# Start-up of the graph layer kernel: first x block loaded, split and multiplied in two column halves, with the first-layer weight loads reordered

A Trainium2 kernel in raw Bass, reviewed for correctness before it was run.

## The reference

~~~python
import numpy as np
import jax
import jax.numpy as jnp
def _softmax(x, axis=-1):
    return jax.nn.softmax(x, axis=axis)
def _gelu(x):
    return jax.nn.gelu(x, approximate=True)
def _silu(x):
    return jax.nn.silu(x)
def _sigmoid(x):
    return jax.nn.sigmoid(x)
def _layernorm(x, axis=-1, eps=1e-05):
    m = jnp.mean(x, axis=axis, keepdims=True)
    v = jnp.var(x, axis=axis, keepdims=True)
    return (x - m) / jnp.sqrt(v + eps)
def _scatter_add(tgt, idx, src, axis=0):
    return tgt.at[idx].add(src)
def _segment_sum(src, seg, n):
    return jax.ops.segment_sum(src, seg, n)
kernel_name = 'mk_adj_resnorm_d1_adj_r2_9e2533'
def setup_inputs(seed: int=0):
    np.random.seed(seed)
    _w = jnp.asarray
    def _rec_inputs():
        import jax
        import jax.numpy as jnp
        _gk = jax.random.key(seed)
        x = -0.0002928 + 1 * jax.random.normal(jax.random.fold_in(_gk, 1), (4096, 256), jnp.float32)
        _a = jax.random.bernoulli(jax.random.fold_in(_gk, 2), 0.00195312, (4096, 4096))
        _a = jnp.logical_or(_a, jnp.eye(4096, dtype=bool))
        _af = _a.astype(jnp.float32)
        _af = _af / jnp.maximum(_af.sum(-1, keepdims=True), 1.0)
        adj = _af
        return (x, adj)
    x, adj = _rec_inputs()
    def _L0_gnn_setup():
        import jax, jax.numpy as jnp
        import numpy as np
        N = 4096
        D = 256
        H = 256
        def _graph_conv(feats, adj, W, b):
            agg = adj @ feats
            cat = jnp.concatenate([feats, agg], axis=-1)
            return jax.nn.relu(jnp.einsum('nd,df->nf', cat, W) + b)
        key = jax.random.key(seed)
        k1, k2, k3, k4 = jax.random.split(key, 4)
        x = jax.random.normal(k1, (N, D), dtype=jnp.float32)
        adj = jax.random.uniform(k2, (N, N), dtype=jnp.float32)
        adj = adj / jnp.sum(adj, axis=-1, keepdims=True)
        lim1 = float(np.sqrt(6.0 / (2 * D + H)))
        lim2 = float(np.sqrt(6.0 / (2 * H + H)))
        W1 = jax.random.uniform(k3, (2 * D, H), dtype=jnp.float32, minval=-lim1, maxval=lim1)
        W2 = jax.random.uniform(k4, (2 * H, H), dtype=jnp.float32, minval=-lim2, maxval=lim2)
        b1 = jnp.zeros((H,), dtype=jnp.float32)
        b2 = jnp.zeros((H,), dtype=jnp.float32)
        return {'x': x, 'adj': adj, 'W1': W1, 'b1': b1, 'W2': W2, 'b2': b2}
    _L0_gnn_all = _L0_gnn_setup()
    _L0_gnn_in = {k: v for k, v in _L0_gnn_all.items() if k in ('W1', 'b1', 'W2', 'b2')}
    del _L0_gnn_all
    return {'x': x, 'adj': adj, 'L0_gnn_W1': _L0_gnn_in['W1'], 'L0_gnn_b1': _L0_gnn_in['b1'], 'L0_gnn_W2': _L0_gnn_in['W2'], 'L0_gnn_b2': _L0_gnn_in['b2']}
def reference(x, adj, L0_gnn_W1, L0_gnn_b1, L0_gnn_W2, L0_gnn_b2):
    import jax
    import jax.numpy as jnp
    def _L0_gnn_ref(x, adj, W1, b1, W2, b2):
        import jax, jax.numpy as jnp
        import numpy as np
        N = 4096
        D = 256
        H = 256
        def _graph_conv(feats, adj, W, b):
            agg = adj @ feats
            cat = jnp.concatenate([feats, agg], axis=-1)
            return jax.nn.relu(jnp.einsum('nd,df->nf', cat, W) + b)
        h = _graph_conv(x, adj, W1, b1)
        out = jax.nn.relu(_graph_conv(h, adj, W2, b2) + h)
        return out
    x = _layernorm(x + _L0_gnn_ref(x, adj, L0_gnn_W1, L0_gnn_b1, L0_gnn_W2, L0_gnn_b2), axis=-1)
    return x
_drawn_inputs = setup_inputs
def setup_inputs(seed=0):
    import zlib
    import numpy as np
    out = dict(_drawn_inputs(seed))
    spreads = {'L0_gnn_b1': (0.0, 0.1), 'L0_gnn_b2': (0.0, 0.1)}
    factors = {}
    for name, (base, spread) in spreads.items():
        noise = np.random.default_rng([zlib.crc32(name.encode()), seed]).standard_normal(out[name].shape)
        drawn = base * np.exp(spread * noise) if base else spread * noise
        out[name] = jnp.asarray(drawn.astype(out[name].dtype))
    for name, factor in factors.items():
        out[name] = (out[name] * factor).astype(out[name].dtype)
    return out
~~~

## The kernel before

This version passed the check below.

~~~python
from contextlib import ExitStack
import concourse.bass as bass
from concourse import mybir
F32 = mybir.dt.float32
F32R = mybir.dt.float32r
ALU = mybir.AluOpType
ACT = mybir.ActivationFunctionType
P = 128
BLOCK = 512
CK = 2
EPS = 1e-5
def graph_resnorm_kernel(nc, adj_t, x_t, w1, w2, b1, b2, ident, h_t, out):
    BLOCKS, CHUNKS = adj_t.shape[:2]
    KT = CHUNKS * CK
    HALVES = x_t.shape[2]
    D = HALVES * P
    TILES = BLOCK // P
    PAIR = TILES // 2
    RING = 4
    assert HALVES * BLOCK == CK * BLOCK and CHUNKS % RING == 0 and BLOCKS % RING == 0
    CPB = CHUNKS // BLOCKS
    EVAC_AT = RING - 2
    ROWS_AT = 4
    SELF_AT = 11
    STORE_AT = 9
    with ExitStack() as ctx:
        def sb(name, shape, dt=F32, where=ctx):
            return where.enter_context(nc.sbuf_tensor(name, shape, dt))
        def sem(name):
            return ctx.enter_context(nc.semaphore(name))
        raw = [sb(f"raw{i}", [P, CK, BLOCK]) for i in range(RING)]
        chunk_hi = [sb(f"chunk_hi{i}", [P, CK, BLOCK], F32R) for i in range(RING)]
        chunk_lo = [sb(f"chunk_lo{i}", [P, CK, BLOCK], F32R) for i in range(RING)]
        w_raw = sb("w_raw", [P, HALVES, D])
        w_hi = [sb(f"w_hi{i}", [P, HALVES, D], F32R) for i in range(2)]
        w_lo = [sb(f"w_lo{i}", [P, HALVES, D], F32R) for i in range(2)]
        feat_raw = sb("feat_raw", [P, HALVES, BLOCK])
        feat_hi = sb("feat_hi", [P, HALVES, BLOCK], F32R)
        feat_lo = sb("feat_lo", [P, HALVES, BLOCK], F32R)
        act_t = sb("act_t", [P, HALVES, BLOCK])
        bias1 = sb("bias1", [P, HALVES])
        bias2 = sb("bias2", [P, HALVES])
        identity = sb("identity", [P, P])
        stats = sb("stats", [P, TILES, 6])
        mean = sb("mean", [P, TILES])
        diff = sb("diff", [P, TILES])
        spread = sb("spread", [P, TILES])
        var_eps = sb("var_eps", [P, TILES])
        minus_half = sb("minus_half", [P, TILES])
        rstd = sb("rstd", [P, TILES])
        shift = sb("shift", [P, TILES])
        z_hi = sb("z_hi", [P, KT, D], F32R)
        z_lo = sb("z_lo", [P, KT, D], F32R)
        with ExitStack() as first:
            y_hi = sb("y_hi", [P, KT, D], F32R, first)
            y_lo = sb("y_lo", [P, KT, D], F32R, first)
        res_h = sb("res_h", [P, HALVES, BLOCK])
        res_x = sb("res_x", [P, HALVES, BLOCK])
        norm = [sb(f"norm{pair}", [P, PAIR, D]) for pair in range(2)]
        acc = ctx.enter_context(nc.psum_tensor("acc", [P, HALVES, BLOCK], F32))
        rows = [ctx.enter_context(nc.psum_tensor(f"rows{i}", [P, TILES, D], F32)) for i in range(2)]
        raw_landed = [sem(f"raw_landed{i}") for i in range(RING)]
        const_landed = sem("const_landed")
        w_landed = sem("w_landed")
        feat_landed = sem("feat_landed")
        res_landed = sem("res_landed")
        h_stored = sem("h_stored")
        out_stored = [sem(f"out_stored{pair}") for pair in range(2)]
        hi_ready = sem("hi_ready")
        lo_ready = sem("lo_ready")
        chunk_used = sem("chunk_used")
        w_hi_ready = sem("w_hi_ready")
        w_lo_ready = sem("w_lo_ready")
        feat_hi_ready = sem("feat_hi_ready")
        feat_lo_ready = sem("feat_lo_ready")
        feat_used = sem("feat_used")
        y_hi_ready = sem("y_hi_ready")
        y_lo_ready = sem("y_lo_ready")
        z_hi_ready = sem("z_hi_ready")
        z_lo_ready = sem("z_lo_ready")
        half_done = sem("half_done")
        act_ready = sem("act_ready")
        sum_ready = sem("sum_ready")
        resid_ready = sem("resid_ready")
        turned = sem("turned")
        stats_ready = sem("stats_ready")
        pair_ready = sem("pair_ready")
        mean_ready = sem("mean_ready")
        eps_ready = sem("eps_ready")
        minus_half_ready = sem("minus_half_ready")
        rstd_ready = sem("rstd_ready")
        shift_ready = sem("shift_ready")
        norm_ready = [sem(f"norm_ready{pair}") for pair in range(2)]
        def chunks_before(layer, b):
            return BLOCKS + layer * BLOCKS * CHUNKS + b * CHUNKS
        def blocks_before(layer, b):
            return layer * BLOCKS + b
        def self_split(layer, b):
            return 2 * b if layer == 0 else 2 * BLOCKS + b
        def h_split(b):
            return 2 * b + 1
        block = ctx.enter_context(nc.Block())
        @block.sync
        def _(sp):
            def load_chunk(src, slot, n):
                if not isinstance(n, int) or n >= RING:
                    sp.wait_ge(lo_ready, n - RING + 1)
                sp.dma_start(raw[slot][:], src).then_inc(raw_landed[slot], 16)
            def load_weights(w, part, n):
                if n:
                    sp.wait_ge(w_lo_ready, n)
                sp.dma_start(w_raw[:], w[part]).then_inc(w_landed, 16)
            def load_feats(layer, b, first):
                if layer == 0 and not first:
                    sp.wait_ge(feat_lo_ready, self_split(0, b) - 1)
                if layer == 1 and first:
                    sp.wait_ge(feat_lo_ready, self_split(1, 0) - 1)
                    sp.wait_ge(h_stored, 16 * (BLOCKS - 1))
                if layer == 1 and not first:
                    sp.wait_ge(feat_lo_ready, self_split(1, b))
                src = x_t if layer == 0 else h_t
                sp.dma_start(feat_raw[:], src[b]).then_inc(feat_landed, 16)
            def store_h(b):
                sp.wait_ge(act_ready, HALVES * (b + 1))
                sp.dma_start(h_t[b], act_t[:]).then_inc(h_stored, 16)
            def load_residuals(b):
                sp.dma_start(res_h[:], h_t[b]).then_inc(res_landed, 16)
                sp.dma_start(res_x[:], x_t[b]).then_inc(res_landed, 16)
            def store_rows(b):
                for pair in range(2):
                    sp.wait_ge(norm_ready[pair], b + 1)
                    sp.dma_start(out[b, pair], norm[pair][:]).then_inc(out_stored[pair], 16)
            def load_block(layer, b, first=False):
                for c in range(CHUNKS):
                    load_chunk(adj_t[b, c], c % RING,
                               chunks_before(layer, b) + c)
                    if c == 0:
                        load_feats(layer, b, first)
                    if c == STORE_AT and layer == 0 and not first:
                        store_h(b - 1)
                    if c == STORE_AT and layer == 1 and first:
                        store_h(BLOCKS - 1)
                        sp.wait_ge(h_stored, 16 * BLOCKS)
                        sp.wait_ge(chunk_used, chunks_before(1, 0))
                        load_residuals(0)
                    if c == STORE_AT and layer == 1 and not first:
                        sp.wait_ge(resid_ready, HALVES * b)
                        load_residuals(b)
                    if c == CHUNKS - 3 and layer == 1 and not first:
                        store_rows(b - 1)
            for b in range(BLOCKS):
                load_chunk(x_t[b], b % RING, b)
                if b == 0:
                    load_weights(w1, 1, 0)
                if b == 1:
                    load_weights(w1, 0, 1)
                if b == 3:
                    sp.dma_start(bias1[:], b1).then_inc(const_landed, 16)
                    sp.dma_start(bias2[:], b2).then_inc(const_landed, 16)
                    sp.dma_start(identity[:], ident).then_inc(const_landed, 16)
            load_weights(w2, 1, 2)
            load_block(0, 0, first=True)
            with sp.Fori(1, BLOCKS) as b:
                load_block(0, b)
            load_weights(w2, 0, 3)
            load_block(1, 0, first=True)
            with sp.Fori(1, BLOCKS) as b:
                load_block(1, b)
            store_rows(BLOCKS - 1)
            for pair in range(2):
                sp.wait_ge(out_stored[pair], 16 * BLOCKS)
        @block.scalar
        def _(act):
            def chunk_high(c, n):
                act.wait_ge(raw_landed[c % RING], fills(n, c))
                if not isinstance(n, int) or n >= RING:
                    act.wait_ge(chunk_used, n - RING + 1)
                nc.scalar.activation(chunk_hi[c % RING][:], raw[c % RING][:],
                                     ACT.Copy).then_inc(hi_ready, 1)
            def fills(n, c):
                return n // RING * 16 + 16 if isinstance(n, int) else (n - c) * (16 // RING) + c // RING * 16 + 16
            def weights_high(n):
                act.wait_ge(w_landed, 16 * (n + 1))
                if n == 2:
                    act.wait_ge(chunk_used, BLOCKS)
                if n == 3:
                    act.wait_ge(feat_used, self_split(0, BLOCKS - 1) + 1)
                nc.scalar.activation(w_hi[n % 2][:], w_raw[:], ACT.Copy).then_inc(w_hi_ready, 1)
            def y_high(b):
                act.wait_ge(chunk_used, b + 1)
                nc.scalar.activation(y_hi[:, b * TILES:(b + 1) * TILES, :], rows[b % 2][:],
                                     ACT.Copy).then_inc(y_hi_ready, 1)
            def z_high(b):
                act.wait_ge(feat_used, h_split(b) + 1)
                nc.scalar.activation(z_hi[:, bass.ds(b * TILES, TILES), :], rows[0][:],
                                     ACT.Copy).then_inc(z_hi_ready, 1)
            def feat_high(src, n):
                if not isinstance(n, int) or n:
                    act.wait_ge(feat_used, n)
                nc.scalar.activation(feat_hi[:], src, ACT.Copy).then_inc(feat_hi_ready, 1)
            def self_high(layer, b):
                act.wait_ge(feat_landed, 16 * (blocks_before(layer, b) + 1))
                feat_high(feat_raw[:], self_split(layer, b))
            def evacuate(layer, b):
                bias = (bias1, bias2)[layer]
                for half in range(HALVES):
                    if half == 0:
                        act.wait_ge(half_done, blocks_before(layer, b) + 1)
                    else:
                        act.wait_ge(chunk_used, chunks_before(layer, b) + CHUNKS)
                    nc.scalar.activation(act_t[:, half, :], acc[:, half, :], ACT.Relu,
                                         bias=bias[:, half:half + 1]).then_inc(act_ready, 1)
            def h_high(b):
                act.wait_ge(act_ready, HALVES * (b + 1))
                feat_high(act_t[:], h_split(b))
            def normalize(b):
                act.wait_ge(shift_ready, b + 1)
                for j in range(PAIR):
                    at = slice(PAIR + j, PAIR + j + 1)
                    last = nc.scalar.activation(norm[1][:, j, :], rows[1][:, PAIR + j, :],
                                                ACT.Identity, bias=shift[:, at], scale=rstd[:, at])
                last.then_inc(norm_ready[1], 1)
            def split_block(layer, b, first=False):
                of_h = (b - 1 if layer == 0 else BLOCKS - 1) if first == (layer == 1) else None
                for c in range(CHUNKS):
                    if layer == 0 and first and c < RING:
                        y_high(BLOCKS - RING + c)
                    chunk_high(c, chunks_before(layer, b) + c)
                    if layer == 0 and first and c == RING:
                        weights_high(2)
                    if of_h is not None and c == EVAC_AT:
                        evacuate(0, of_h)
                    if of_h is not None and c == EVAC_AT + 1:
                        h_high(of_h)
                    if of_h is not None and c == ROWS_AT + RING + 1:
                        z_high(of_h)
                    if layer == 1 and not first and c == EVAC_AT:
                        evacuate(1, b - 1)
                    if layer == 1 and not first and c == ROWS_AT + RING + 3:
                        normalize(b - 1)
                    if layer == 1 and first and c == SELF_AT - 2:
                        weights_high(3)
                    if c == SELF_AT - 1:
                        self_high(layer, b)
                act_t_free(layer, b, first)
            def act_t_free(layer, b, first):
                if layer == 0 and not first:
                    act.wait_ge(h_stored, 16 * b)
                if layer == 1 and first:
                    act.wait_ge(h_stored, 16 * BLOCKS)
                if layer == 1 and not first:
                    act.wait_ge(turned, 2 * b)
                    act.wait_ge(out_stored[1], 16 * b)
            for b in range(BLOCKS):
                if b >= RING:
                    y_high(b - RING)
                chunk_high(b, b)
                if b == 0:
                    weights_high(0)
                if b == 2:
                    weights_high(1)
            act.wait_ge(const_landed, 48)
            split_block(0, 0, first=True)
            with act.Fori(1, BLOCKS) as b:
                split_block(0, b)
            split_block(1, 0, first=True)
            with act.Fori(1, BLOCKS) as b:
                split_block(1, b)
            evacuate(1, BLOCKS - 1)
            normalize(BLOCKS - 1)
        @block.vector
        def _(dve):
            def low(out_lo, src, hi):
                return nc.vector.tensor_tensor(out=out_lo, in0=src, in1=hi.bitcast(F32),
                                               op=ALU.subtract)
            def chunk_low(c, n):
                dve.wait_ge(hi_ready, n + 1)
                low(chunk_lo[c % RING][:], raw[c % RING][:], chunk_hi[c % RING][:]).then_inc(lo_ready, 1)
            def weights_low(n):
                dve.wait_ge(w_hi_ready, n + 1)
                low(w_lo[n % 2][:], w_raw[:], w_hi[n % 2][:]).then_inc(w_lo_ready, 1)
            def y_low(b):
                dve.wait_ge(y_hi_ready, b + 1)
                at = slice(b * TILES, (b + 1) * TILES)
                low(y_lo[:, at, :], rows[b % 2][:], y_hi[:, at, :]).then_inc(y_lo_ready, 1)
            def z_low(b):
                dve.wait_ge(z_hi_ready, b + 1)
                at = bass.ds(b * TILES, TILES)
                low(z_lo[:, at, :], rows[0][:], z_hi[:, at, :]).then_inc(z_lo_ready, 1)
            def feat_low(src, n):
                dve.wait_ge(feat_hi_ready, n + 1)
                low(feat_lo[:], src, feat_hi[:]).then_inc(feat_lo_ready, 1)
            def residuals(b):
                dve.wait_ge(res_landed, 2 * 16 * (b + 1))
                for half in range(HALVES):
                    dve.wait_ge(act_ready, HALVES * blocks_before(1, b) + half + 1)
                    nc.vector.tensor_tensor(out=act_t[:, half, :], in0=act_t[:, half, :],
                                            in1=res_h[:, half, :], op=ALU.add).then_inc(sum_ready, 1)
                    dve.wait_ge(sum_ready, HALVES * b + half + 1)
                    nc.vector.scalar_tensor_tensor(out=act_t[:, half, :], in0=act_t[:, half, :],
                                                   scalar=0.0, in1=res_x[:, half, :], op0=ALU.max,
                                                   op1=ALU.add).then_inc(resid_ready, 1)
            def normalize(b):
                for j in range(TILES):
                    if j % PAIR == 0:
                        dve.wait_ge(turned, 2 * b + j // PAIR + 1)
                    nc.vector.bn_stats(stats[:, j, :], rows[1][:, j, :]).then_inc(stats_ready, 1)
                dve.wait_ge(stats_ready, TILES * (b + 1))
                nc.vector.tensor_tensor(out=mean[:], in0=stats[:, :, 1], in1=stats[:, :, 4],
                                        op=ALU.add).then_inc(pair_ready, 1)
                nc.vector.tensor_tensor(out=diff[:], in0=stats[:, :, 1], in1=stats[:, :, 4],
                                        op=ALU.subtract).then_inc(pair_ready, 1)
                nc.vector.scalar_tensor_tensor(out=spread[:], in0=stats[:, :, 2], scalar=EPS * D,
                                               in1=stats[:, :, 5], op0=ALU.add,
                                               op1=ALU.add).then_inc(pair_ready, 1)
                dve.wait_ge(pair_ready, 3 * (b + 1))
                nc.vector.tensor_scalar(mean[:], mean[:], 0.5, None, ALU.mult).then_inc(mean_ready, 1)
                nc.vector.scalar_tensor_tensor(out=diff[:], in0=diff[:], scalar=0.25, in1=diff[:],
                                               op0=ALU.mult, op1=ALU.mult).then_inc(mean_ready, 1)
                dve.wait_ge(mean_ready, 2 * (b + 1))
                nc.vector.scalar_tensor_tensor(out=var_eps[:], in0=spread[:], scalar=1.0 / D,
                                               in1=diff[:], op0=ALU.mult,
                                               op1=ALU.add).then_inc(eps_ready, 1)
                dve.wait_ge(rstd_ready, b + 1)
                nc.vector.scalar_tensor_tensor(out=shift[:], in0=mean[:], scalar=-1.0, in1=rstd[:],
                                               op0=ALU.mult, op1=ALU.mult).then_inc(shift_ready, 1)
                for j in range(PAIR):
                    last = nc.vector.tensor_scalar(norm[0][:, j, :], rows[1][:, j, :],
                                                   mean[:, j:j + 1], rstd[:, j:j + 1],
                                                   ALU.subtract, ALU.mult)
                last.then_inc(norm_ready[0], 1)
            def split_block(layer, b, first=False):
                of_h = (b - 1 if layer == 0 else BLOCKS - 1) if first == (layer == 1) else None
                for c in range(CHUNKS):
                    if layer == 0 and first and c < RING:
                        y_low(BLOCKS - RING + c)
                    chunk_low(c, chunks_before(layer, b) + c)
                    if layer == 0 and first and c == RING:
                        weights_low(2)
                    if of_h is not None and c == EVAC_AT + 1:
                        feat_low(act_t[:], h_split(of_h))
                    if of_h is not None and c == ROWS_AT + RING + 1:
                        z_low(of_h)
                    if layer == 1 and not first and c == EVAC_AT + 1:
                        residuals(b - 1)
                    if layer == 1 and not first and c == ROWS_AT + RING + 1:
                        normalize(b - 1)
                    if layer == 1 and first and c == SELF_AT - 2:
                        weights_low(3)
                    if c == SELF_AT - 1:
                        feat_low(feat_raw[:], self_split(layer, b))
                if layer == 1 and not first:
                    dve.wait_ge(out_stored[0], 16 * b)
            for b in range(BLOCKS):
                if b >= RING:
                    y_low(b - RING)
                chunk_low(b, b)
                if b == 0:
                    weights_low(0)
                if b == 2:
                    weights_low(1)
            split_block(0, 0, first=True)
            with dve.Fori(1, BLOCKS) as b:
                split_block(0, b)
            split_block(1, 0, first=True)
            with dve.Fori(1, BLOCKS) as b:
                split_block(1, b)
            residuals(BLOCKS - 1)
            normalize(BLOCKS - 1)
        @block.gpsimd
        def _(pool):
            nc.gpsimd.memset(minus_half[:], -0.5).then_inc(minus_half_ready, 1)
            pool.wait_ge(minus_half_ready, 1)
            with pool.Fori(0, BLOCKS) as b:
                pool.wait_ge(eps_ready, b + 1)
                nc.gpsimd.tensor_tensor(out=rstd[:], in0=var_eps[:], in1=minus_half[:],
                                        op=ALU.pow).then_inc(rstd_ready, 1)
        @block.tensor
        def _(pe):
            def product(dst, stationary, moving, start, stop):
                (sh, sl), (mh, ml) = stationary, moving
                nc.tensor.matmul(dst, sh, mh, start=start, stop=False)
                nc.tensor.matmul(dst, sh, ml, start=False, stop=False)
                return nc.tensor.matmul(dst, sl, mh, start=False, stop=stop)
            def row_products(dst, hi, lo):
                for j in range(TILES):
                    n = slice(j * P, (j + 1) * P)
                    for f in range(HALVES):
                        last = product(dst[:, j, :], (hi[:, f, n], lo[:, f, n]),
                                       (w_hi[0][:, f, :], w_lo[0][:, f, :]),
                                       f == 0, f == HALVES - 1)
                return last
            def make_y(b):
                pe.wait_ge(lo_ready, b + 1)
                if b >= 2:
                    pe.wait_ge(y_lo_ready, b - 1)
                row_products(rows[b % 2], chunk_hi[b % RING], chunk_lo[b % RING])\
                    .then_inc(chunk_used, 1)
            def make_z(b):
                pe.wait_ge(feat_lo_ready, h_split(b) + 1)
                row_products(rows[0], feat_hi, feat_lo).then_inc(feat_used, 1)
            def self_term(layer, b):
                pe.wait_ge(feat_lo_ready, self_split(layer, b) + 1)
                for half in range(HALVES):
                    g = slice(half * P, (half + 1) * P)
                    for f in range(HALVES):
                        last = product(acc[:, half, :], (w_hi[1][:, f, g], w_lo[1][:, f, g]),
                                       (feat_hi[:, f, :], feat_lo[:, f, :]), False, False)
                last.then_inc(feat_used, 1)
            def aggregate(layer, b, c):
                v_hi, v_lo = ((y_hi, y_lo), (z_hi, z_lo))[layer]
                pe.wait_ge(lo_ready, chunks_before(layer, b) + c + 1)
                for half in range(HALVES):
                    if c == 0 and not (layer == 0 and isinstance(b, int)):
                        pe.wait_ge(act_ready, HALVES * (blocks_before(layer, b) - 1) + half + 1)
                    g = slice(half * P, (half + 1) * P)
                    for j in range(CK):
                        k = c * CK + j
                        last = product(acc[:, half, :], (v_hi[:, k, g], v_lo[:, k, g]),
                                       (chunk_hi[c % RING][:, j, :], chunk_lo[c % RING][:, j, :]),
                                       k == 0, k == KT - 1)
                    if c == CHUNKS - 1 and half == 0:
                        last.then_inc(half_done, 1)
                last.then_inc(chunk_used, 1)
            def turn(b):
                for half in range(HALVES):
                    pe.wait_ge(resid_ready, HALVES * b + half + 1)
                    for j in range(TILES):
                        last = nc.tensor.transpose(rows[1][:, j, half * P:(half + 1) * P],
                                                   act_t[:, half, j * P:(j + 1) * P], identity[:])
                        if half == HALVES - 1 and j % PAIR == PAIR - 1:
                            last.then_inc(turned, 1)
            def block_products(layer, b, first=False):
                of_h = (b - 1 if layer == 0 else BLOCKS - 1) if first == (layer == 1) else None
                for c in range(CHUNKS):
                    if first and layer == 0 and c % CPB == 0:
                        pe.wait_ge(y_lo_ready, c // CPB + 1)
                    if first and layer == 1 and c == 0:
                        pe.wait_ge(z_lo_ready, BLOCKS - 1)
                    if first and layer == 1 and c == CHUNKS - CPB:
                        pe.wait_ge(z_lo_ready, BLOCKS)
                    aggregate(layer, b, c)
                    if c == ROWS_AT and of_h is not None:
                        if layer == 0:
                            pe.wait_ge(w_lo_ready, 3)
                        make_z(of_h)
                    if c == ROWS_AT and layer == 1 and not first:
                        turn(b - 1)
                    if c == SELF_AT:
                        if first:
                            pe.wait_ge(w_lo_ready, 2 * (layer + 1))
                        self_term(layer, b)
                if layer == 0 and first:
                    pe.wait_ge(y_lo_ready, BLOCKS)
                if layer == 0 and not first:
                    pe.wait_ge(z_lo_ready, b)
                if layer == 1 and not first:
                    pe.wait_ge(norm_ready[0], b)
                    pe.wait_ge(norm_ready[1], b)
            pe.wait_ge(w_lo_ready, 1)
            for b in range(BLOCKS):
                make_y(b)
            block_products(0, 0, first=True)
            with pe.Fori(1, BLOCKS) as b:
                block_products(0, b)
            block_products(1, 0, first=True)
            pe.wait_ge(const_landed, 48)
            with pe.Fori(1, BLOCKS) as b:
                block_products(1, b)
            turn(BLOCKS - 1)
def kernel(x, adj, L0_gnn_W1, L0_gnn_b1, L0_gnn_W2, L0_gnn_b2):
    import numpy as np
    import concourse.bacc as bacc
    from concourse.bass_utils import run_bass_kernel_spmd
    n, d = x.shape
    blocks, kt, halves = n // BLOCK, n // P, d // P
    ready = np.ascontiguousarray
    def weights(w):
        return ready(np.asarray(w).reshape(2, halves, P, d).transpose(0, 2, 1, 3))
    arrays = {
        "adj_t": ready(np.asarray(adj).reshape(blocks, BLOCK, kt // CK, CK, P)
                       .transpose(0, 2, 4, 3, 1)),
        "x_t": ready(np.asarray(x).reshape(blocks, BLOCK, halves, P).transpose(0, 3, 2, 1)),
        "w1": weights(L0_gnn_W1),
        "w2": weights(L0_gnn_W2),
        "b1": ready(np.asarray(L0_gnn_b1).reshape(halves, P).T),
        "b2": ready(np.asarray(L0_gnn_b2).reshape(halves, P).T),
        "ident": np.eye(P, dtype=np.float32),
    }
    nc = bacc.Bacc("TRN2", target_bir_lowering=False, num_devices=1)
    ins = {name: nc.dram_tensor(name, a.shape, F32, kind="ExternalInput").ap()
           for name, a in arrays.items()}
    h_t = nc.dram_tensor("h_t", arrays["x_t"].shape, F32).ap()
    out = nc.dram_tensor("out", (blocks, 2, P, BLOCK // P // 2, d), F32, kind="ExternalOutput").ap()
    graph_resnorm_kernel(nc, h_t=h_t, out=out, **ins)
    got = run_bass_kernel_spmd(nc, [arrays], core_ids=[0]).results[0]["out"]
    return ready(got.transpose(0, 1, 3, 2, 4).reshape(n, d))
~~~

## The change

The change shortens the time before TensorE issues its first product. The first x block is loaded in two column halves, HEAD and REST, with the neighbour half of W1 queued between them, so that rounding, low-part subtraction and the first two row tiles can begin once half the block has landed. The self half of W1 is needed only later, so its load moves behind the first four x blocks and its split moves to the trip after them. Arithmetic and steady-state loops stay as they were.

~~~diff
--- before.py
+++ after.py
@@ -18,8 +18,9 @@
     PAIR = TILES // 2
     RING = 4
     assert HALVES * BLOCK == CK * BLOCK and CHUNKS % RING == 0 and BLOCKS % RING == 0
     CPB = CHUNKS // BLOCKS
+    HEAD, REST = slice(0, PAIR * P), slice(PAIR * P, BLOCK)
     EVAC_AT = RING - 2
     ROWS_AT = 4
     SELF_AT = 11
     STORE_AT = 9
@@ -59,8 +60,11 @@
         norm = [sb(f"norm{pair}", [P, PAIR, D]) for pair in range(2)]
         acc = ctx.enter_context(nc.psum_tensor("acc", [P, HALVES, BLOCK], F32))
         rows = [ctx.enter_context(nc.psum_tensor(f"rows{i}", [P, TILES, D], F32)) for i in range(2)]
         raw_landed = [sem(f"raw_landed{i}") for i in range(RING)]
+        head_landed = sem("head_landed")
+        head_hi_ready = sem("head_hi_ready")
+        head_lo_ready = sem("head_lo_ready")
         const_landed = sem("const_landed")
         w_landed = sem("w_landed")
         feat_landed = sem("feat_landed")
         res_landed = sem("res_landed")
@@ -147,15 +151,15 @@
                         sp.wait_ge(resid_ready, HALVES * b)
                         load_residuals(b)
                     if c == CHUNKS - 3 and layer == 1 and not first:
                         store_rows(b - 1)
-            for b in range(BLOCKS):
+            sp.dma_start(raw[0][:, :, HEAD], x_t[0, :, :, HEAD]).then_inc(head_landed, 16)
+            load_weights(w1, 1, 0)
+            sp.dma_start(raw[0][:, :, REST], x_t[0, :, :, REST]).then_inc(raw_landed[0], 16)
+            for b in range(1, BLOCKS):
                 load_chunk(x_t[b], b % RING, b)
-                if b == 0:
-                    load_weights(w1, 1, 0)
-                if b == 1:
+                if b == 3:
                     load_weights(w1, 0, 1)
-                if b == 3:
                     sp.dma_start(bias1[:], b1).then_inc(const_landed, 16)
                     sp.dma_start(bias2[:], b2).then_inc(const_landed, 16)
                     sp.dma_start(identity[:], ident).then_inc(const_landed, 16)
             load_weights(w2, 1, 2)
@@ -250,15 +254,20 @@
                     act.wait_ge(h_stored, 16 * BLOCKS)
                 if layer == 1 and not first:
                     act.wait_ge(turned, 2 * b)
                     act.wait_ge(out_stored[1], 16 * b)
-            for b in range(BLOCKS):
+            act.wait_ge(head_landed, 16)
+            nc.scalar.activation(chunk_hi[0][:, :, HEAD], raw[0][:, :, HEAD],
+                                 ACT.Copy).then_inc(head_hi_ready, 1)
+            weights_high(0)
+            act.wait_ge(raw_landed[0], 16)
+            nc.scalar.activation(chunk_hi[0][:, :, REST], raw[0][:, :, REST],
+                                 ACT.Copy).then_inc(hi_ready, 1)
+            for b in range(1, BLOCKS):
                 if b >= RING:
                     y_high(b - RING)
                 chunk_high(b, b)
-                if b == 0:
-                    weights_high(0)
-                if b == 2:
+                if b == RING:
                     weights_high(1)
             act.wait_ge(const_landed, 48)
             split_block(0, 0, first=True)
             with act.Fori(1, BLOCKS) as b:
@@ -350,15 +359,20 @@
                     if c == SELF_AT - 1:
                         feat_low(feat_raw[:], self_split(layer, b))
                 if layer == 1 and not first:
                     dve.wait_ge(out_stored[0], 16 * b)
-            for b in range(BLOCKS):
+            dve.wait_ge(head_hi_ready, 1)
+            low(chunk_lo[0][:, :, HEAD], raw[0][:, :, HEAD],
+                chunk_hi[0][:, :, HEAD]).then_inc(head_lo_ready, 1)
+            weights_low(0)
+            dve.wait_ge(hi_ready, 1)
+            low(chunk_lo[0][:, :, REST], raw[0][:, :, REST],
+                chunk_hi[0][:, :, REST]).then_inc(lo_ready, 1)
+            for b in range(1, BLOCKS):
                 if b >= RING:
                     y_low(b - RING)
                 chunk_low(b, b)
-                if b == 0:
-                    weights_low(0)
-                if b == 2:
+                if b == RING:
                     weights_low(1)
             split_block(0, 0, first=True)
             with dve.Fori(1, BLOCKS) as b:
                 split_block(0, b)
@@ -381,10 +395,10 @@
                 (sh, sl), (mh, ml) = stationary, moving
                 nc.tensor.matmul(dst, sh, mh, start=start, stop=False)
                 nc.tensor.matmul(dst, sh, ml, start=False, stop=False)
                 return nc.tensor.matmul(dst, sl, mh, start=False, stop=stop)
-            def row_products(dst, hi, lo):
-                for j in range(TILES):
+            def row_products(dst, hi, lo, tiles=range(TILES)):
+                for j in tiles:
                     n = slice(j * P, (j + 1) * P)
                     for f in range(HALVES):
                         last = product(dst[:, j, :], (hi[:, f, n], lo[:, f, n]),
                                        (w_hi[0][:, f, :], w_lo[0][:, f, :]),
@@ -456,10 +470,15 @@
                     pe.wait_ge(z_lo_ready, b)
                 if layer == 1 and not first:
                     pe.wait_ge(norm_ready[0], b)
                     pe.wait_ge(norm_ready[1], b)
+            pe.wait_ge(head_lo_ready, 1)
             pe.wait_ge(w_lo_ready, 1)
-            for b in range(BLOCKS):
+            row_products(rows[0], chunk_hi[0], chunk_lo[0], range(PAIR))
+            pe.wait_ge(lo_ready, 1)
+            row_products(rows[0], chunk_hi[0], chunk_lo[0], range(PAIR, TILES))\
+                .then_inc(chunk_used, 1)
+            for b in range(1, BLOCKS):
                 make_y(b)
             block_products(0, 0, first=True)
             with pe.Fori(1, BLOCKS) as b:
                 block_products(0, b)
~~~

## The check

The check is the build for the chip, then a run in the instruction-level simulator with its race detector on. The run must end, and the outputs must be finite and agree with the reference within bounds. The ways it can end:

A. it passes
B. a data race: two accesses to the same memory (SBUF, PSUM or DRAM) that nothing orders, a PSUM bank conflict among them
C. a semaphore race: a wait that different increments can meet, or an increment or clear that is not ordered with a wait and can change what the wait sees
D. deadlock or hang: instructions wait on each other for ever, whether the build finds the cycle, the simulator stops, or the run times out
E. NaN or inf turns up in an output or on the way
F. wrong values: finite, but they differ from the reference by more than the check allows
G. a read of memory that was never written or still holds another tile's data, or an access out of bounds
H. the build refuses the kernel: no space, an operand or instruction that the hardware rules do not allow, or a check of the builder such as low-precision accumulation
I. the chip stops the program with an error

## The review, before the run

Sizes: BLOCKS 8, CHUNKS 16, RING 4, TILES 4, PAIR 2, HALVES = CK = 2. HEAD is columns 0–255 and REST is 256–511. Row tiles 0 and 1 read `n` up to 256, so `range(PAIR)` reads only HEAD columns.

**Two halves of slot 0 in flight (least trusted).** ACT reads `raw[0][:, :, HEAD]` while the REST DMA may still be landing. DVE subtracts HEAD while ACT may be writing REST of `chunk_hi[0]`. PE reads HEAD while DVE writes REST of `chunk_lo[0]`. Within a partition HEAD is bytes 0–1023 and 2048–3071; REST is 1024–2047 and 3072–4095. They interleave but share no byte. Only a detector that compares bounding ranges would report a race, since 0–3071 and 1024–4095 overlap as ranges.

Each half has its own chain:
- HEAD: `head_landed` 16, `head_hi_ready` 1, `head_lo_ready` 1, then PE.
- REST: `raw_landed[0]` 16, `hi_ready` 1, `lo_ready` 1, then PE before `range(PAIR, TILES)`.

**Reuse of slot 0.**
- The chunk 4 load waits for `lo_ready` >= 1, posted by the REST subtraction. The HEAD subtraction is earlier on the same in-order engine, and it waited for ACT's HEAD read. Both readers of both halves are therefore finished. The passing version already relied on in-order completion, for example `last.then_inc(norm_ready[0], 1)`.
- `chunk_high(4)` waits for `chunk_used` >= 1, which only the second `row_products` call posts; the HEAD products precede it on PE.
- `chunk_low(4)` waits for `hi_ready` >= 5, which follows that wait.

**Counts.**
- `raw_landed[0]` gets 16 from REST and 16 from chunk 4. `fills(4, 4)` is 32, and HEAD does not disturb it because it has its own semaphore.
- `hi_ready`, `lo_ready` and `chunk_used` each still gain one for block 0 and eight over the prologue, so `chunks_before` holds.
- Each new semaphore is incremented once and waited on once. Chunk 4 cannot meet the first wait on `raw_landed[0]`, because it is issued after `lo_ready` >= 1.

**Weights.**
- W1 part 0 overwrites `w_raw` after `w_lo_ready` >= 1, so both readers of part 1 are done.
- `weights_high(1)` waits for `w_landed` >= 32. The second load is issued only after the first was consumed, so increments cannot mix.
- W2 part 1 waits for `w_lo_ready` >= 2. Overwriting `w_hi[0]` still waits for `chunk_used` >= 8.
- The first `self_term` waits for `w_lo_ready` >= 2, so the later split of part 0 is covered. ACT and DVE both place it at `b == RING`.

**Deadlock.**
- SP issues HEAD, weights, REST and blocks 1–3 without waiting. Its first wait, `w_lo_ready` >= 1, needs only HEAD and the weights.
- ACT and DVE both work in the order HEAD, weights, REST.
- At b = 4, ACT's `y_high(0)` needs `chunk_used` 1, which needs only block 0 and the first weights.
- `weights_high(1)` needs a load SP issued before block 4. SP's later wait for `w_lo_ready` 2 is met in DVE's trip 4, whose inputs SP has already issued. There is no cycle.

**PSUM.** `rows[0]` spans two banks: tiles 0 and 1 in the first, tiles 2 and 3 in the second. Each tile's group of six matmuls finishes before the next `start`, as before. ACT reads after `chunk_used` 1, and `make_y(2)` waits for `y_lo_ready` 1.

**Build and layout.** `x_t[0, :, :, HEAD]` and `raw[0][:, :, HEAD]` are both [128, 2, 256] fp32 with 1 KiB inner runs. The same-size bitcast of a strided view keeps a unit inner step. All operands start at partition 0. No SBUF is added, and three semaphores fit well inside the 256 named on the Trainium skill page "Trainium Kernel Development and Optimization".

**Uninitialised reads and numerics.** PE touches REST only after `lo_ready` 1. The products, their order within each tile and the rounding are unchanged.

Chances: A 93%, B 3%, C 1%, D 1%, E 0.3%, F 0.5%, G 0.4%, H 0.7%, I 0.1%.

Forecast: A.

## The result

The version passed the check.

## Which parts matter

Each of these was run through the same check:

- the change without its part at lines 254 to 254 (from `for b in range(BLOCKS):`) of the kernel before: deadlocked ("DeadlockException: Deadlock detected! / simulate(): machine quiescent with 19 timeline(s) still parked — deadlock: /   core 0 I-1289: parked on SemWait { wait: SyncWait { sync_type: semaphore, id: 134, ant_name: Some("eps_ready"), wait_mode: sem_ge_reg, wait_value: None, wait_reg: Some("Pool_tmp_1286") }, receive_overhead_ns: 35 }")
- the change without its part at lines 258 to 354 (from `if b == 0:`) of the kernel before: deadlocked ("DeadlockException: Deadlock detected! / simulate(): machine quiescent with 21 timeline(s) still parked — deadlock: /   core 0 I-1289: parked on SemWait { wait: SyncWait { sync_type: semaphore, id: 134, ant_name: Some("eps_ready"), wait_mode: sem_ge_reg, wait_value: None, wait_reg: Some("Pool_tmp_1286") }, receive_overhead_ns: 35 }")

## Why

**Two halves of slot 0.** `HEAD` is columns 0–255 and `REST` is 256–511, so no byte is shared. Each half has its own chain.
- HEAD: `head_landed`, `head_hi_ready`, `head_lo_ready`, then `pe.wait_ge(head_lo_ready, 1)`.
- REST: `raw_landed[0]`, `hi_ready`, `lo_ready`, then `pe.wait_ge(lo_ready, 1)` before `range(PAIR, TILES)`.

One alternative would be to wait only on `raw_landed[0]` for the whole block. The Trainium skill page "DMA: Bandwidth & Descriptors" says that sharing a queue is no substitute for waiting on a DMA's own completion semaphore, and the version waits for each half on its own. That alternative alone was not run.

The pass, with the race detector on, shows that it does not object to accesses to these interleaved halves that nothing orders.

**Reuse of slot 0.** Chunk 4's load waits for `lo_ready` >= 1. The REST subtraction posts it, and it follows the HEAD subtraction on DVE. That one in turn followed ACT's HEAD read, through `dve.wait_ge(head_hi_ready, 1)`. Posting `lo_ready` from HEAD instead would let chunk 4 overwrite REST too early (not run).

**Counts.** Block 0 still adds exactly one to `hi_ready`, `lo_ready` and `chunk_used`, so `chunks_before` stays right. HEAD's DMA increments a separate semaphore, so `fills(4, 4)` = 32 still means that chunk 4 has landed.

**Edits that must agree across engines.** The two runs with a part left out decide this; the causes below are traced from the code.

*Line 254 left out (ACT's opening).* ACT keeps `for b in range(BLOCKS):` without the HEAD activation and without `weights_high(0)`.
- DVE's first instruction, `dve.wait_ge(head_hi_ready, 1)`, has no poster, so DVE posts nothing.
- PE stays at `pe.wait_ge(head_lo_ready, 1)`.
- SP stays at W1's second load, on `w_lo_ready` >= 1.
- ACT stays at `y_high(0)` in trip 4, on `chunk_used` >= 1.

*Lines 258 to 354 left out (ACT's weight trip and DVE's opening).* `head_lo_ready` has no poster, so PE never starts, and `weights_low(0)` is gone. There is also a cycle:
- ACT, in trip 2, reaches `weights_high(1)` before `chunk_high(3)` and waits for `w_landed` >= 32.
- SP would supply that after block 3's load, but first waits for `w_lo_ready` >= 1.
- The first remaining poster on DVE is `weights_low(1)` in trip 4. It comes after `chunk_low(3)`, which waits for `hi_ready` >= 4, that is, for ACT's `chunk_high(3)`.

In both messages the printed waiter is Pool's `eps_ready`. `eps_ready` is posted only in DVE's `normalize`, which DVE never reaches. Pool is a late victim and not the origin.

**Weights.** W1 part 0 overwrites `w_raw` only after `w_lo_ready` >= 1. The first `self_term` waits for `w_lo_ready` >= 2, so moving that split to `b == RING` is covered.

**Not settled.** Both runs removed a whole side of a handshake, so neither tests a single wait for a race. No timing is shown, so whether TensorE starts sooner is open.

## On a chip

Slot 0's reuse takes the REST instruction's completion as proof that the earlier HEAD instruction on the same engine is finished; the code rests on this, and no chip run is shown for it. The pass says nothing of start-up time on a chip either, since no timing is shown.

## The review in hindsight

The forecast of A was right. The deciding step was giving each half its own chain and then checking reuse: "The HEAD subtraction is earlier on the same in-order engine, and it waited for ACT's HEAD read." The count that block 0 still adds one to each shared semaphore closed the other large risk.

The deadlock section traced the order "HEAD, weights, REST" on both ACT and DVE. The two runs with parts left out show something narrower: with one engine's opening missing, the machine stops. They do not test a different order. The review did not say what happens when the sides disagree, but the version under review did not call for it.

The bounding-range suspicion was named as the place of least trust and left open with 3% on B. The pass closed it for this detector. No real flaw stands out.

## What to carry to other kernels

When the first trip is peeled out of a loop that several engines run in step, list every new semaphore with its poster and its waiter, and check that each call moved out of the loop still appears exactly once on each engine. In the two runs with parts left out, one engine's opening was missing (in the second, ACT's weight trip was also put back), and both ended in a deadlock. The waiter a deadlock message prints may be a late victim: here it was Pool on `eps_ready`, while the missing posts were on ACT or DVE in the first block. When one load becomes two DMAs in flight together and work on the first part is to start before the second has landed, give each its own completion semaphore and wait, because a shared queue is no substitute for them.
